# Transformer decoder layer: self-attention, cross-attention, quantized feed-forward

A Trainium2 kernel in raw Bass, and a series of changes to it. Each change is traced through the code, then its result is given.

Cross-attention runs a Python batch, a `Fori` over the middle batches and a last batch, each of 64 blocks in which PE writes scores to `ps_s`, ACT takes exponentials into the ring `probs`, and PE multiplies by `v` into `ps_pv`. `cross_schedule` spreads side work over the blocks' slots: score maxima ("mx"), DVE's "norm", and jobs that all share the one PSUM tile `ps_job`. PE writes each maximum's scores into one of two `ps_mx` tiles and DVE reduces them; `mx_done` counts the matmuls, and `mx_taken` counts the reductions and frees a tile for the matmul two later. Jobs in the slots are numbered by `job_numbers`, after 13 issued before batch 0; `job_done` counts those that PE finished and `job_taken` those that ACT or DVE emptied. After the 64 maxima of a half, DVE's `split_max` prepares `mx_split`, which an "ext" job transposes for the next use of `q2`.

## The inputs

The reference program's inputs, by name, type and shape:

~~~text
x: float32 [4, 512, 512]
ctx_2048: float32 [4, 1024, 512]
mask_BxS2_bf1: bool [4, 1024]
L0_attn_q_proj: float32 [512, 512]
L0_attn_q_bias: float32 [512]
L0_attn_k_proj: float32 [512, 512]
L0_attn_k_bias: float32 [512]
L0_attn_v_proj: float32 [512, 512]
L0_attn_v_bias: float32 [512]
L0_attn_out_proj: float32 [512, 512]
L0_attn_out_bias: float32 [512]
L0_xattn_Wq: float32 [512, 512]
L0_xattn_Wk: float32 [512, 128]
L0_xattn_Wv: float32 [512, 128]
L0_xattn_Wo: float32 [512, 512]
L0_ffn_w_gate: float32 [2048, 512]
L0_ffn_w_up: float32 [2048, 512]
L0_ffn_w_down: float32 [512, 2048]
~~~

## The kernel

This version passes the check below. Parts that the changes do not touch are left out, as marked.

~~~python
import numpy as np
import concourse.bass as bass
from concourse import mybir
from contextlib import ExitStack
F32 = mybir.dt.float32
BF16 = mybir.dt.bfloat16
U8 = mybir.dt.uint8
ACT = mybir.ActivationFunctionType
ALU = mybir.AluOpType
AX = mybir.AxisListType
P = 128
B, S, D = 4, 512, 512
S2 = 1024
H, DH = 16, 32
G = 4
HPG = H // G
I = 2048
KT = D // P
NT = S // P
KVT = S2 // P
MI = I // P
EPS = 1e-5
SCALE = DH ** -0.5
MAGIC = 1.5 * 2.0 ** 23
MASKED = -2.0 ** 100
def self_attention(nc, A, x_sb):
    with ExitStack() as ctx:
        def sb(name, shape, dt=F32):
            return ctx.enter_context(nc.sbuf_tensor("a_" + name, shape, dt))
        def sem(name):
            return ctx.enter_context(nc.semaphore("a_" + name))
# ... lines 32 to 57 left out
        ps_qkv = [ctx.enter_context(nc.psum_tensor(f"a_ps_qkv{n}", [P, D], F32)) for n in range(4)]
        ps_t = ctx.enter_context(nc.psum_tensor("a_ps_t", [P, D], F32))
        ps_o = [ctx.enter_context(nc.psum_tensor(f"a_ps_o{n}", [P, D], F32)) for n in range(2)]
# ... lines 61 to 77 left out
        ROWS = 11
        STEPS_ATT = 4 + 3 * (3 + 9)
        STEPS_LN = B * 4 + 1 + B
        NRING = len(ps_qkv)
# ... lines 82 to 93 left out
        def _(pool):
            nc.gpsimd.memset(eps[:], EPS).then_inc(eps_set, 1)
# ... lines 96 to 102 left out
            def exps(i, b):
                act.wait_ge(score_ready, (B - 1) * i + b)
                nc.scalar.activation(e[:, 0:b + 1, :], score[:, 0:b + 1, :], ACT.Exp, scale=SCALE).then_inc(exp_done, 1)
            def transposed(i):
                for b in range(B):
                    act.wait_ge(t_done, B * i + b + 1)
                    if not isinstance(i, int):
                        act.wait_ge(out_done, B * i)
                    nc.scalar.copy(cxT[:, b], ps_t[:].rearrange("p (k t) -> p k t", k=KT)).then_inc(t_taken, 1)
            def stds(i):
                if isinstance(i, int) and i == 0:
                    act.wait_ge(eps_set, 1)
                act.wait_ge(var_ready, i + 1)
                nc.scalar.activation(std[:], var[:], ACT.Sqrt, bias=eps[:, 0:1], scale=1.0 / D).then_inc(std_done, 1)
# ... lines 117 to 137 left out
        def _(pe):
            def project(i, b, first=False):
                for w in range(3):
                    n = 3 * b + w
                    if not first or n >= NRING:
                        pe.wait_ge(qkv_taken, 3 * B * i + n - NRING + 1)
                    for k in range(KT):
                        last = nc.tensor.matmul(slot(i, n), xT[:, k, b, :], w_qkv[:, k, w * D:(w + 1) * D],
                                                start=k == 0, stop=k == KT - 1)
                    last.then_inc(qkv_done, 1)
            def slot(i, n):
                return ps_qkv[n % 4][:]
            def transpose(i):
                for b in range(B):
                    pe.wait_ge(ctx_ready, B * i + b + 1)
                    if b or not (isinstance(i, int) and i == 0):
                        pe.wait_ge(t_taken, B * i + b)
                    for k in range(KT):
                        last = nc.tensor.transpose(ps_t[:, k * P:(k + 1) * P], cx[:, b, k * P:(k + 1) * P], ident[:])
                    last.then_inc(t_done, 1)
# ... lines 158 to 189 left out
        def _(dve):
            done = [0]
            start = [0]
            def link(ins):
                done[0] += 1
                ins.then_inc(step, 1)
                dve.wait_ge(step, start[0] + done[0])
            def count(ins, other):
                ins.then_inc(other, 1)
            def row(i, b, first=False):
                for w in range(3):
                    n = 3 * b + w
# ... lines 202 to 205 left out
                q, k, v = (qkv[:, w] for w in range(3))
                if not first:
                    dve.wait_ge(t_done, B * i)
                if b == 0:
                    nc.vector.tensor_copy(cx[:, 0, :], v[:, 0, :]).then_inc(ctx_ready, 1)
                    return
                n = b + 1
                pr = prod[:, 0:n, :]
# ... lines 214 to 232 left out
                dve.wait_ge(ctx_ready, B * i + b + 1)
            def norm(i):
                dve.wait_ge(xn_in, 16 * i + 16)
                for b in range(B):
# ... lines 237 to 245 left out
                nc.vector.scalar_tensor_tensor(out=var[:], in0=sq[:], scalar=D / 4.0, in1=var[:], op0=ALU.mult,
                                               op1=ALU.add).then_inc(var_ready, 1)
                link(nc.vector.tensor_scalar(mean[:], mean[:], 0.5, None, ALU.mult))
                dve.wait_ge(std_done, i + 1)
                link(nc.vector.reciprocal(rstd[:], std[:]))
                for b in range(B):
                    link(nc.vector.tensor_scalar(
                        x_sb[:, bass.ds(B * i + b, 1), :].rearrange("p o c -> p (o c)"), y[:, b, :],
                        mean[:, b:b + 1], rstd[:, b:b + 1], ALU.subtract, ALU.mult))
            dve.wait_ge(consts_in, 48)
            for b in range(B):
                row(0, b, True)
            start[0] += done[0]
            done[0] = 0
            def tile(i):
                row(i, 0)
                row(i, 1)
                norm(i - 1)
                row(i, 2)
                row(i, 3)
            tile(1)
            per = done[0]
            start0 = start[0] + per
            with dve.Fori(2, NT) as i:
                start[0] = start0 + (i - 2) * per
                done[0] = 0
                tile(i)
            start[0] = start0 + (NT - 2) * per
            done[0] = 0
            norm(NT - 1)
MASK_ROW = 9
def cross_schedule(turn):
    slots = {n: [] for n in range(BLOCKS + 1)}
    if turn != "first":
        slots[1].append(("den", G - 1, "before"))
        for t in range(NT):
            slots[4 + t].append(("out", t, "before"))
        slots[STD_SLOT + 2].append(("norm", 0, "before"))
    for m in range(MX):
        slots[MX_FROM[1] + m * MX_SPAN // MX].append(("mx", 1, m))
        if turn != "last":
            slots[MX_FROM[0] + m * MX_SPAN // MX].append(("mx", 0, m))
    slots[29].append(("ext", 1, 0))
    for u in range(G - 1):
        slots[(u + 1) * BPU + 1].append(("den", u, "now"))
    if turn != "last":
        for kind, n, at in (("T", 0, 11), ("T", 1, 12), ("T", 2, 13), ("T", 3, 14), ("Q", 0, 15), ("Q", 1, 16), ("Q", 2, 18),
                            ("Q", 3, 19), ("K", 0, 21), ("K", 1, 23), ("V", 0, 25), ("V", 1, 27)):
            slots[at].append((kind, n, 0))
        slots[60].append(("ext", 0, 0))
    else:
        slots[BLOCKS].append(("den", G - 1, "end"))
        slots[BLOCKS] += [("out", t, "end") for t in range(NT)] + [("norm", 0, "end")]
    return {n: sorted(slots[n], key=lambda j: j[0] != "mx") for n in slots}
def job_numbers(slots):
    names = [j for n in sorted(slots) for j in slots[n] if j[0] not in ("mx", "norm")]
    return {j: n for n, j in enumerate(names)}
HALF_HEADS = H // 2
BPU = 2 * KVT
BLOCKS = G * BPU
MX = HALF_HEADS * NT * 2
MX_SPAN = 24
MX_FROM = (BLOCKS // 2 + 4, 5)
STD_SLOT = 8
RING = 4
FIRST = [("T", t, 0) for t in range(NT)] + [("Q", g, 0) for g in range(G)] + [("K", c, 0) for c in range(2)] \
    + [("V", c, 0) for c in range(2)]
def cross_attention(nc, A, x_sb):
    with ExitStack() as ctx:
        def sb(name, shape, dt=F32):
            return ctx.enter_context(nc.sbuf_tensor("c_" + name, shape, dt))
        def sem(name):
            return ctx.enter_context(nc.semaphore("c_" + name))
        wq = sb("wq", [P, KT, D])
        wk = sb("wk", [P, KT, P])
        wv = sb("wv", [P, KT, P])
        wo = sb("wo", [P, KT, D])
        ident = sb("ident", [P, P])
        ident_b = sb("ident_b", [P, P], BF16)
        ones = sb("ones", [P, DH])
        eps = sb("eps", [P, 1])
        mask = sb("mask", [B, S2], U8)
        mask_b = sb("mask_b", [B, S2], BF16)
        mask_rows = nc.dram_tensor("mask_rows", [B, S2], BF16, kind="Internal").ap()
        ctxT = sb("ctxT", [P, KT, S2])
        xcur = sb("xcur", [P, NT, D])
        xT = sb("xT", [P, KT, S])
        y = xT
        full = sb("full", [P, 2, S])
        q_hi = sb("q_hi", [P, G, S], BF16)
        q_mid = sb("q_mid", [P, G, S], BF16)
        q_lo = sb("q_lo", [P, G, S], BF16)
        k_hi = sb("k_hi", [P, S2], BF16)
        k_mid = sb("k_mid", [P, S2], BF16)
        k_lo = sb("k_lo", [P, S2], BF16)
        v_next = sb("v_next", [P, KVT, P])
        v = sb("v", [P, KVT, P])
        q1 = sb("q1", [P, 2, HALF_HEADS, S], BF16)
        q2 = sb("q2", [P, 2, HALF_HEADS, S], BF16)
        k1 = sb("k1", [P, 2, 2, S2], BF16)
        k2 = sb("k2", [P, 2, 2, S2], BF16)
        probs = sb("probs", [P, RING, 2 * S])
# ... lines 348 to 350 left out
        mx_parts = sb("mx_parts", [P, NT * HALF_HEADS, 2])
        mx = sb("mx", [P, NT * HALF_HEADS])
        mx_rest = sb("mx_rest", [P, NT * HALF_HEADS])
        mx_split = sb("mx_split", [P, NT * HALF_HEADS, 3], BF16)
# ... lines 355 to 362 left out
        ps_s = [ctx.enter_context(nc.psum_tensor(f"c_ps_s{n}", [P, 2 * S], F32)) for n in range(2)]
        ps_mx = [ctx.enter_context(nc.psum_tensor(f"c_ps_mx{n}", [P, S], F32)) for n in range(2)]
        ps_pv = ctx.enter_context(nc.psum_tensor("c_ps_pv", [P, S], F32))
        ps_job = ctx.enter_context(nc.psum_tensor("c_ps_job", [P, S], F32))
# ... lines 367 to 376 left out
        max_in = [sem(f"max_in{h}") for h in range(2)]
        s_done = sem("s_done")
        exp_done = sem("exp_done")
        summed = sem("summed")
# ... lines 381 to 394 left out
        ADDS = G * (KVT - 2) * 2
        TURNS = ("first", "middle", "last")
        SLOTS = {turn: cross_schedule(turn) for turn in TURNS}
        JOBS = {turn: job_numbers(SLOTS[turn]) for turn in TURNS}
        PRE = len(FIRST) + 1
        S1_IN, S2_IN, MAX_IN, CTX_IN = 16 * (3 * HPG + 3 * 2 + 2), 16 * (3 * HPG + 3 * 2), 16 * HALF_HEADS, 32
        def turn_of(b):
            return "middle" if not isinstance(b, int) else "first" if b == 0 else "last" if b == B - 1 else "middle"
        def job(b, name):
            first, middle = len(JOBS["first"]), len(JOBS["middle"])
            before = 0 if isinstance(b, int) and b == 0 else first + middle * (b - 1)
            return before + PRE + JOBS[turn_of(b)][name]
        def projected(b, kind, n):
            return FIRST.index((kind, n, 0)) if isinstance(b, int) and b == 0 else job(b - 1, (kind, n, 0))
        def summed_group(b, u):
            if u < G - 1:
                return job(b, ("den", u, "now"))
            return job(b, ("den", u, "end")) if turn_of(b) == "last" else job(b + 1, ("den", u, "before"))
        def block_of(n):
            return n // BPU, n % BPU // 2, n % 2
        def add_of(n):
            u, kt, p = block_of(n)
            return ((KVT - 2) * 2) * u + 2 * (max(kt, 1) - 1) + p + 1
        block = ctx.enter_context(nc.Block())
        @block.sync
        def _(sp):
# ... lines 421 to 424 left out
            def load(b):
                sp.dma_start(ctxT[:], A["ctxT"][bass.ds(b, 1)].rearrange("o (k p) s -> p (o k) s", p=P)).then_inc(ctx_in, 16)
                src = x_sb[:].rearrange("p (t b) d -> p t b d", b=B)[:, :, bass.ds(b, 1), :].rearrange("p t o d -> p t (o d)")
                sp.dma_start(xcur[:], src).then_inc(ctx_in, 16)
# ... lines 429 to 443 left out
            def send_max(b, half, last=False):
                for h in range(HALF_HEADS):
                    sp.dma_start(q2[96:99, half, h, :], mx_rows[3 * h:3 * h + 3, half, :]).then_inc(max_in[half], 16)
# ... lines 447 to 456 left out
            def batch(b):
                later = not isinstance(b, int)
                last = turn_of(b) == "last"
                value = sp.snap if later else (lambda count: count)
                loads_used = value(projected(b, "V", 1) + 1)
                scores_before = value(BLOCKS * b)
                rows_1 = value(job(b, ("ext", 1, 0)) + 1)
                this = value(b)
                if not last:
                    following = value(b + 1)
                    parts_next = value(6 * b + 12)
                    scores_half = value(BLOCKS * b + BLOCKS // 2)
                    rows_0 = value(job(b, ("ext", 0, 0)) + 1)
                    sp.wait_ge(job_done, loads_used)
                    load(following)
                if later or b:
                    sp.wait_ge(s_done, scores_before)
                stack(this, 1)
                sp.wait_ge(job_taken, rows_1)
                send_max(this, 1)
                if not last:
                    sp.wait_ge(s_done, scores_half)
                    sp.wait_ge(split_ready, parts_next)
                    stack(following, 0)
# ... lines 481 to 487 left out
        def _(pool):
            nc.gpsimd.memset(q2[96:128], 0.0).then_inc(q2_zeroed, 1)
            pool.wait_ge(q2_zeroed, 1)
            def batch(b):
                for n in range(BLOCKS):
                    u, kt, p = block_of(n)
                    if kt in (0, KVT - 1):
                        continue
                    pool.wait_ge(exp_done, BLOCKS * b + n + 1)
                    to = acc[:, 2 * p:2 * p + 2, :]
                    p_new = probs[:, n % RING, :].rearrange("p (h s) -> p h s", h=2)
# ... lines 499 to 513 left out
        def _(act):
# ... lines 515 to 518 left out
            for half in range(2):
                act.dma_start(k1[96:128, half], A["k1_ext"]).then_inc(consts_in, 16)
                act.dma_start(k2[96:128, half], A["k2_ext"]).then_inc(consts_in, 16)
            def take(kind, n, at, after_copy=None, after_norms=None):
                act.wait_ge(job_done, at + 1)
                if kind == "T":
                    if n == 0 and after_norms is not None:
                        act.wait_ge(x_ready, NT * after_norms)
                    nc.scalar.copy(xT[:, :, n * P:(n + 1) * P],
                                   ps_job[:].rearrange("p (k t) -> p k t", k=KT)).then_inc(job_taken, 1)
                elif kind == "V":
                    if after_copy is not None:
                        act.wait_ge(v_ready, after_copy)
                    nc.scalar.copy(v_next[:, 4 * n:4 * n + 4, :],
                                   ps_job[:].rearrange("p (k c) -> p k c", k=4)).then_inc(job_taken, 1)
                elif kind == "ext":
                    nc.scalar.copy(mx_rows[:, n, :], ps_job[:].bitcast(BF16)[0:3 * HALF_HEADS, 0:S]).then_inc(job_taken, 1)
            def take_parts(b, kind, n, at):
# ... lines 537 to 547 left out
            def take_v(b):
                if not isinstance(b, int) or b:
                    act.wait_ge(job_taken, projected(b, "V", 1) + 1)
                nc.scalar.copy(v[:], v_next[:]).then_inc(v_ready, 1)
            def side(b, slot):
                for kind, n, m in SLOTS[turn_of(b)][slot]:
                    if kind in ("Q", "K"):
                        take_parts(b + 1, kind, n, job(b, (kind, n, m)))
                    elif kind in ("T", "V"):
                        take(kind, n, job(b, (kind, n, m)), b + 1,
                             None if isinstance(b, int) and b == 0 else b)
                    elif kind == "ext":
                        if n == 0:
                            act.wait_ge(max_in[0], MAX_IN * b + MAX_IN)
                        elif not isinstance(b, int) or b:
                            act.wait_ge(max_in[1], MAX_IN * b)
                        take(kind, n, job(b, (kind, n, m)))
            def take_group(b, u):
                act.wait_ge(pv_done, G * KVT * b + KVT * (u + 1))
                nc.scalar.copy(cT[:, u, :], ps_pv[:]).then_inc(pv_taken, 1)
# ... lines 568 to 575 left out
            def batch(b):
                for n in range(BLOCKS):
                    act.wait_ge(s_done, BLOCKS * b + n + 1)
                    if n >= RING:
                        old = n - RING
# ... lines 581 to 584 left out
                        else:
                            act.wait_ge(summed, ADDS * b + add_of(old))
                    elif turn_of(b) != "first":
                        old = n - RING
                        act.wait_ge(pv_done, G * KVT * b + old // 2 + 1)
# ... lines 590 to 594 left out
                    if n % BPU == 1 and n > BPU:
                        take_group(b, n // BPU - 1)
                    elif n == 1 and turn_of(b) != "first":
                        take_group(b - 1, G - 1)
                        take_v(b)
                    side(b, n)
                    if n == STD_SLOT and turn_of(b) != "first":
                        root(b - 1)
                if turn_of(b) == "last":
                    take_group(b, G - 1)
                    side(b, BLOCKS)
                    root(b)
            def root(b):
                act.wait_ge(var_ready, b + 1)
                nc.scalar.activation(std[:], var[:], ACT.Sqrt, bias=eps[:, 0:1], scale=1.0 / D).then_inc(std_done, 1)
# ... lines 610 to 615 left out
        def _(pe):
            def do_job(b, kind, n, at):
                if not (isinstance(at, int) and at == 0):
                    pe.wait_ge(job_taken, at)
                if kind == "T":
                    if n == 0:
                        pe.wait_ge(ctx_in, CTX_IN * b + CTX_IN)
                    for k in range(KT):
                        i = nc.tensor.transpose(ps_job[:, k * P:(k + 1) * P], xcur[:, n, k * P:(k + 1) * P], ident[:])
                elif kind == "Q":
                    for k in range(KT):
                        i = nc.tensor.matmul(ps_job[:], wq[:, k, n * P:(n + 1) * P], xT[:, k, :], start=k == 0, stop=k == KT - 1)
                elif kind == "K":
                    for k in range(KT):
                        i = nc.tensor.matmul(ps_job[:], wk[:, k, :], ctxT[:, k, n * S:(n + 1) * S],
                                             start=k == 0, stop=k == KT - 1)
                elif kind == "V":
                    for t in range(4):
                        for k in range(KT):
                            i = nc.tensor.matmul(ps_job[:, t * P:(t + 1) * P], ctxT[:, k, (4 * n + t) * P:(4 * n + t + 1) * P],
                                                 wv[:, k, :], start=k == 0, stop=k == KT - 1)
                elif kind == "ext":
                    pe.wait_ge(mx_split_ready, (2 * b + 1) if n == 0 else 2 * b + 2)
                    for t in range(NT):
                        i = nc.tensor.transpose(ps_job[:].bitcast(BF16)[0:3 * HALF_HEADS, t * P:(t + 1) * P],
                                                mx_split[:, t * HALF_HEADS:(t + 1) * HALF_HEADS, :]
                                                .rearrange("p h s -> p (h s)"), ident_b[:])
                elif kind == "den":
                    pe.wait_ge(summed, ADDS * b + (KVT - 2) * 2 * (n + 1))
                    for j in range(HPG):
                        nc.tensor.matmul(ps_job[32 * j:32 * j + 32, :], ones[:], acc[:, j, :], start=True, stop=False)
                    for j in range(HPG):
                        i = nc.tensor.matmul(ps_job[32 * j:32 * j + 32, :], ones[:],
                                             probs[:, (BPU - 2 + j // 2) % RING, (j % 2) * S:(j % 2 + 1) * S],
                                             start=False, stop=True)
                elif kind == "out":
                    if n == 0:
                        pe.wait_ge(group_ready, G * b + G)
                    for g in range(G):
                        i = nc.tensor.matmul(ps_job[:], cT[:, g, n * P:(n + 1) * P], wo[:, g, :], start=g == 0, stop=g == G - 1)
                i.then_inc(job_done, 1)
            def maxima(b, half, m):
                h, t, c = m // (2 * NT), m // 2 % NT, m % 2
                if m == 0:
                    pe.wait_ge(stack1_in[half], S1_IN * b + S1_IN)
                seq = 2 * MX * b + MX * half + m
                if m >= 2 or not (isinstance(b, int) and b == 0 and half == 0):
                    pe.wait_ge(mx_taken, seq - 1)
                nc.tensor.matmul(ps_mx[m % 2][:], q1[:, half, h, t * P:(t + 1) * P], k1[:, half, h // HPG, c * S:(c + 1) * S],
                                 start=True, stop=True).then_inc(mx_done, 1)
            def some_maxima(b, slot, first, end):
                for kind, half, m in [j for j in SLOTS[turn_of(b)][slot] if j[0] == "mx"][first:end]:
                    maxima(b if half == 1 else b + 1, half, m)
            def side(b, slot):
                for kind, n, m in SLOTS[turn_of(b)][slot]:
                    if kind not in ("mx", "norm"):
                        following = kind in ("T", "Q", "K", "V") or (kind == "ext" and n == 0)
                        of = b + 1 if following else b - 1 if m == "before" else b
                        do_job(of, kind, n, job(b, (kind, n, m)))
            def values(b, t):
                u, kt = t // KVT, t % KVT
                pe.wait_ge(exp_done, BLOCKS * b + 2 * t + 2)
                if kt == 0 and (u or not isinstance(b, int) or b):
                    pe.wait_ge(pv_taken, G * b + u)
                if kt == 0 and u == 0:
                    pe.wait_ge(v_ready, b + 1)
                for j in range(HPG):
                    i = nc.tensor.matmul(ps_pv[32 * j:32 * j + 32, :], v[:, kt, 32 * u:32 * u + 32],
                                         probs[:, (2 * t + j // 2) % RING, (j % 2) * S:(j % 2 + 1) * S],
                                         start=kt == 0, stop=kt == KVT - 1)
                i.then_inc(pv_done, 1)
            def batch(b):
                for n in range(BLOCKS):
                    u, kt, p = block_of(n)
                    half = u // 2
                    if n % (BLOCKS // 2) == 0:
                        pe.wait_ge(stack1_in[half], S1_IN * b + S1_IN)
                        pe.wait_ge(stack2_in[half], S2_IN * b + S2_IN)
                        pe.wait_ge(max_in[half], MAX_IN * b + MAX_IN)
                    if n >= 2 or not isinstance(b, int) or b:
                        pe.wait_ge(exp_done, BLOCKS * b + n - 1)
                    for jj in range(2):
                        h = (u % 2) * HPG + 2 * p + jj
                        nc.tensor.matmul(ps_s[n % 2][:, jj * S:(jj + 1) * S], k1[:, half, u % 2, kt * P:(kt + 1) * P],
                                         q1[:, half, h, :], start=True, stop=False)
                        i = nc.tensor.matmul(ps_s[n % 2][:, jj * S:(jj + 1) * S], k2[:, half, u % 2, kt * P:(kt + 1) * P],
                                             q2[:, half, h, :], start=False, stop=True)
                        if jj:
                            i.then_inc(s_done, 1)
                        some_maxima(b, n, jj, jj + 1)
                    if p == 1 and n > 1:
                        values(b, n // 2 - 1)
                    elif p == 1 and turn_of(b) != "first":
                        values(b - 1, BLOCKS // 2 - 1)
                    some_maxima(b, n, 2, None)
                    side(b, n)
                if turn_of(b) == "last":
                    values(b, BLOCKS // 2 - 1)
                    side(b, BLOCKS)
            pe.wait_ge(weights_in, 64)
            pe.wait_ge(consts_in, 16 * 8)
            pe.wait_ge(small_set, 2)
            for at, (kind, n, m) in enumerate(FIRST):
                do_job(0, kind, n, at)
            for m in range(MX):
                maxima(0, 0, m)
            do_job(0, "ext", 0, len(FIRST))
            batch(0)
            with pe.Fori(1, B - 1) as b:
                batch(b)
            batch(B - 1)
        @block.vector
        def _(dve):
            done, start = [0], [0]
            def link(ins):
                done[0] += 1
                ins.then_inc(step, 1)
                dve.wait_ge(step, start[0] + done[0])
            def split(b, kind, n):
                s = n if kind == "Q" else G + n
                hi, mid, lo = (t[:, n, :] for t in (q_hi, q_mid, q_lo)) if kind == "Q" else \
                    (t[:, n * S:(n + 1) * S] for t in (k_hi, k_mid, k_lo))
                dve.wait_ge(full_ready, 6 * b + s + 1)
                dve.wait_ge(job_taken, projected(b, kind, n) + 1)
                link(nc.vector.tensor_tensor(full[:, s % 2, :], full[:, s % 2, :], hi, ALU.subtract))
                link(nc.vector.tensor_copy(mid, full[:, s % 2, :]))
                nc.vector.tensor_tensor(lo, full[:, s % 2, :], mid, ALU.subtract).then_inc(split_ready, 1)
            def maxima(b, half, m):
                h, t, c = m // (2 * NT), m // 2 % NT, m % 2
                seq = 2 * MX * b + MX * half + m
                dve.wait_ge(mx_done, seq + 1)
                nc.vector.tensor_reduce(out=mx_parts[:, t * HALF_HEADS + h, c:c + 1], in_=ps_mx[m % 2][:], axis=AX.X,
                                        op=ALU.max).then_inc(mx_taken, 1)
            def split_max(b, half, sent=None):
                seq = 2 * MX * b + MX * half
                dve.wait_ge(mx_taken, seq + MX)
                parts = mx_split[:]
                link(nc.vector.tensor_tensor(mx[:], mx_parts[:, :, 0], mx_parts[:, :, 1], ALU.max))
                if sent is not None:
                    dve.wait_ge(job_done, sent + 1)
                link(nc.vector.tensor_scalar(parts[:, :, 0], mx[:], -1.0, None, ALU.mult))
                link(nc.vector.scalar_tensor_tensor(out=mx_rest[:], in0=mx[:], scalar=-1.0, in1=parts[:, :, 0],
                                                    op0=ALU.mult, op1=ALU.subtract))
                link(nc.vector.tensor_copy(parts[:, :, 1], mx_rest[:]))
                nc.vector.tensor_tensor(parts[:, :, 2], mx_rest[:], parts[:, :, 1], ALU.subtract).then_inc(mx_split_ready, 1)
            def group(b, u):
                at = summed_group(b, u)
                dve.wait_ge(job_done, at + 1)
                nc.vector.reciprocal(rden[:], ps_job[:]).then_inc(job_taken, 1)
                dve.wait_ge(job_taken, at + 1)
                dve.wait_ge(pv_taken, G * b + u + 1)
                nc.vector.tensor_tensor(cT[:, u, :], cT[:, u, :], rden[:], ALU.mult).then_inc(group_ready, 1)
                dve.wait_ge(group_ready, G * b + u + 1)
            def x_of(b, t):
                return x_sb[:, bass.ds(t * B + b, 1), :].rearrange("p o d -> p (o d)")
            def residual(b, t):
                at = job(b, ("out", t, "end")) if turn_of(b) == "last" else job(b + 1, ("out", t, "before"))
                dve.wait_ge(job_done, at + 1)
                nc.vector.tensor_tensor(y[:, t, :], ps_job[:], x_of(b, t), ALU.add).then_inc(job_taken, 1)
                dve.wait_ge(job_taken, at + 1)
                link(nc.vector.bn_stats(stats[:, t, :], y[:, t, :]))
            def variance(b):
# ... lines 778 to 781 left out
                nc.vector.scalar_tensor_tensor(out=var[:], in0=sq[:], scalar=D / 4.0, in1=var[:], op0=ALU.mult,
                                               op1=ALU.add).then_inc(var_ready, 1)
                link(nc.vector.tensor_scalar(mean[:], mean[:], 0.5, None, ALU.mult))
            def norm(b):
                dve.wait_ge(std_done, b + 1)
                link(nc.vector.reciprocal(rstd[:], std[:]))
                for t in range(NT):
                    nc.vector.tensor_scalar(x_of(b, t), y[:, t, :], mean[:, t:t + 1], rstd[:, t:t + 1], ALU.subtract,
                                            ALU.mult).then_inc(x_ready, 1)
                dve.wait_ge(x_ready, NT * b + NT)
            def side(b, slot):
                for kind, n, m in SLOTS[turn_of(b)][slot]:
                    if kind == "mx":
                        maxima(b if n == 1 else b + 1, n, m)
                        if m == MX - 1:
                            if n == 0:
                                split_max(b + 1, 0, job(b, ("ext", 1, 0)))
                            elif turn_of(b) == "first":
                                split_max(b, 1, PRE - 1)
                            else:
                                split_max(b, 1, job(b - 1, ("ext", 0, 0)))
                    elif kind in ("Q", "K"):
                        split(b + 1, kind, n)
                    elif kind == "den":
                        group(b - 1 if m == "before" else b, n)
                    elif kind == "out":
                        of = b - 1 if m == "before" else b
                        residual(of, n)
                        if n == NT - 1:
                            variance(of)
                    elif kind == "norm":
                        norm(b - 1 if m == "before" else b)
            def batch(b):
                for n in range(BLOCKS + 1):
                    side(b, n)
            dve.wait_ge(consts_in, 16 * 8)
# ... lines 818 to 820 left out
            for kind, n, m in FIRST:
                if kind in ("Q", "K"):
                    split(0, kind, n)
            for m in range(MX):
                maxima(0, 0, m)
            split_max(0, 0)
            start[0] += done[0]
            done[0] = 0
            batch(0)
            first = start[0] + done[0]
            per = 6 + 2 * 6 + 2 * 4 + NT
            with dve.Fori(1, B - 1) as b:
                start[0] = first + (b - 1) * per
                done[0] = 0
                batch(b)
            assert done[0] == per, done[0]
            start[0] = first + (B - 2) * per
            done[0] = 0
            batch(B - 1)
def quantize_weights(nc, A, w_sb, w_mean):
    with ExitStack() as ctx:
        def sb(name, shape, dt=F32):
            return ctx.enter_context(nc.sbuf_tensor("w_" + name, shape, dt))
        def sem(name):
            return ctx.enter_context(nc.semaphore("w_" + name))
        N = D * I // P
# ... lines 847 to 850 left out
        ps = ctx.enter_context(nc.psum_tensor("w_ps", [P, 512], F32))
# ... lines 852 to 861 left out
        def _(sp):
            for m, name in enumerate(("w_gate", "w_up", "w_down")):
                if m == 2:
                    sp.wait_ge(written, 1)
                sp.dma_start(raw[:, m % 2, :].rearrange("p (k n) -> p k n", n=A[name].shape[1]),
                             A[name].rearrange("(k p) n -> p k n", p=P)).then_inc(raw_in[m], 16)
        @block.scalar
        def _(act):
            for m in range(3):
                act.wait_ge(raw_in[m], 16)
                nc.scalar.activation(w_sb[m][:], raw[:, m % 2, :], ACT.Abs, accum_out=total[:, m:m + 1]).then_inc(summed, 1)
        @block.tensor
        def _(pe):
            pe.wait_ge(ones_set, 1)
            for m in range(3):
                pe.wait_ge(summed, m + 1)
                if m:
                    pe.wait_ge(mean_ready, m)
                nc.tensor.matmul(ps[:, 0:1], ones[:], total[:, m:m + 1], start=True, stop=True).then_inc(totalled, 1)
        @block.vector
        def _(dve):
            nc.vector.memset(ones[:], 1.0).then_inc(ones_set, 1)
            for m in range(3):
# ... lines 885 to 894 left out
                dve.wait_ge(biased, m + 1)
                nc.vector.tensor_scalar(w_sb[m][:], w, MAGIC, None, ALU.subtract).then_inc(written, 1)
def feed_forward(nc, A, x_sb, w_sb, w_mean, out):
    with ExitStack() as ctx:
        def sb(name, shape, dt=F32):
            return ctx.enter_context(nc.sbuf_tensor("f_" + name, shape, dt))
        def sem(name):
            return ctx.enter_context(nc.semaphore("f_" + name))
        TILES = NT * B
        CH = I // D
# ... lines 905 to 946 left out
        ps_g = ctx.enter_context(nc.psum_tensor("f_ps_g", [P, D], F32))
        ps_u = ctx.enter_context(nc.psum_tensor("f_ps_u", [P, D], F32))
        ps_y = ctx.enter_context(nc.psum_tensor("f_ps_y", [P, I], F32))
        ps_job = [ctx.enter_context(nc.psum_tensor(f"f_ps_job{n}", [P, D], F32)) for n in range(2)]
# ... lines 951 to 971 left out
        SMALL = 10
        block = ctx.enter_context(nc.Block())
        LAST_TURNS = 2
        def turns(engine, turn):
            turn(0)
            with engine.Fori(1, TILES // 2 - LAST_TURNS) as i:
                turn(i)
            for i in range(TILES // 2 - LAST_TURNS, TILES // 2):
                turn(i)
        FILL = 3
        BANK = {"mixed": (0, 1, 0, 1), "x": (0,), "y": (1, 0), "down": (1,)}
        def without_x(j):
            return max(0, j - (TILES - 3)) if isinstance(j, int) else 0
        def place(j, kind, n):
            has_x = not isinstance(j, int) or j + 3 < TILES
            return {"mixed": n, "x": 4, "y": 4 + has_x + n, "down": 6 + has_x}[kind]
        def job_at(j, kind, n=0):
            return FILL + 8 * j - without_x(j) + place(j, kind, n)
        def taken_at(j, kind, n=0):
            return FILL + 7 * j - without_x(j) + place(j, kind, n)
        def bank(kind, n=0):
            return ps_job[BANK[kind][n]]
# ... lines 994 to 1026 left out
                def link(ins):
                    n[0] += 1
                    ins.then_inc(rstd_step, 1)
                    pool.wait_ge(rstd_step, SMALL * j + n[0])
# ... lines 1031 to 1033 left out
                def small(out, a, b, op):
                    link(nc.gpsimd.tensor_tensor(out, a, b, op))
# ... lines 1036 to 1045 left out
            def turn(i):
                for p in range(2):
                    j = 2 * i + p
                    if not isinstance(i, int) or j + 1 < TILES:
                        stages(j + 1, 1 - p)
                    rstds(j, p)
# ... lines 1052 to 1056 left out
            def take_x(j, p, at):
                act.wait_ge(job_done, at + 1)
                if not isinstance(j, int) or j >= 2:
                    act.wait_ge(up_done, CH * (j - 1))
                nc.scalar.copy(xqT[:, p, :], bank("x")[:].bitcast(BF16)[:, 0:D]).then_inc(job_taken, 1)
            def silus(j, p, chunks=range(CH)):
                for c in chunks:
                    act.wait_ge(gate_done, CH * j + c + 1)
                    if c >= 2 or not isinstance(j, int) or j:
                        act.wait_ge(h_ready, CH * j + c - 1)
                    nc.scalar.activation(act_g[:, c % 2, :], ps_g[:], ACT.Silu,
                                         scale=gate_scale[:, p:p + 1]).then_inc(silu_done, 1)
            def take_mixed(j):
                for n in range(4):
                    act.wait_ge(job_done, job_at(j, "mixed", n) + 1)
                    if n == 0 and (not isinstance(j, int) or j):
                        act.wait_ge(had_done, 4 * j)
                    nc.scalar.copy(hT[:, n * D:(n + 1) * D], bank("mixed", n)[:]).then_inc(job_taken, 1)
            def round_y(j, p):
                act.wait_ge(scale_ready, j + 1)
                if not isinstance(j, int) or j:
                    act.wait_ge(yq_ready, j)
                nc.scalar.activation(y_rounded[:], ps_y[:], ACT.Identity, bias=magic[:, 0:1],
                                     scale=y_scale[:, p:p + 1]).then_inc(y_rounded_ready, 1)
            def take_y(j):
                for n in range(2):
                    act.wait_ge(job_done, job_at(j, "y", n) + 1)
                    if n == 0 and (not isinstance(j, int) or j):
                        act.wait_ge(job_done, job_at(j - 1, "down") + 1)
                    nc.scalar.copy(yqT[:, n * I // 2:(n + 1) * I // 2],
                                   bank("y", n)[:].bitcast(BF16)).then_inc(job_taken, 1)
# ... lines 1088 to 1107 left out
        def _(pe):
            def bank_free(j, kind, n=0):
# ... lines 1110 to 1114 left out
                else:
# ... lines 1116 to 1119 left out
                    pe.wait_ge(job_taken, taken_at(j, *before) + 1)
            def transpose_x(j, p, segment=None):
                pe.wait_ge(xq_ready, j + 1)
                if segment is not None:
# ... lines 1124 to 1198 left out
        def _(dve):
            done, start = [0], [0]
            def link(ins):
                done[0] += 1
                ins.then_inc(step, 1)
                dve.wait_ge(step, start[0] + done[0])
            def x_of(j):
                return x_sb[:, bass.ds(j, 1), :].rearrange("p o d -> p (o d)") if not isinstance(j, int) else x_sb[:, j, :]
# ... lines 1207 to 1219 left out
            def before_x(j):
                if isinstance(j, int) and j - 2 < FILL:
                    return j - 2 + 1
                return job_at(j - 5, "x") + 1
# ... lines 1224 to 1250 left out
            def quantize_y(j):
                dve.wait_ge(y_rounded_ready, j + 1)
                if not isinstance(j, int) or j:
                    dve.wait_ge(job_done, job_at(j - 1, "y", 1) + 1)
                nc.vector.tensor_scalar(yq[:], y_rounded[:], MAGIC, 127.0, ALU.subtract, ALU.min).then_inc(yq_ready, 1)
            def residual(j, p):
# ... lines 1257 to 1262 left out
                nc.vector.bn_stats(stats[:, p, :], z[:, p, :]).then_inc(stats_ready, 1)
            def norm(j, p):
                dve.wait_ge(rstd_step, SMALL * j + SMALL)
                if not isinstance(j, int) or j >= 2:
                    dve.wait_ge(stored[p], (16 * ((j - p) // 2)) if isinstance(j, int) else 8 * (j - p))
                nc.vector.tensor_scalar(res[:, p, :], z[:, p, :], mean[:, p:p + 1], rstd[:, p:p + 1], ALU.subtract,
                                        ALU.mult).then_inc(res_ready, 1)
# ... lines 1270 to 1307 left out
            PER_TURN = 2 * (4 + 1 + 5)
# ... lines 1309 to 1315 left out
def build(nc, A, out):
    with ExitStack() as ctx:
        x_sb = ctx.enter_context(nc.sbuf_tensor("x_sb", [P, NT * B, D], F32))
        self_attention(nc, A, x_sb)
        cross_attention(nc, A, x_sb)
        w_sb = [ctx.enter_context(nc.sbuf_tensor(f"w_{n}", [P, D * I // P], BF16)) for n in ("gate", "up", "down")]
        w_mean = ctx.enter_context(nc.sbuf_tensor("w_mean", [P, 3], F32))
        quantize_weights(nc, A, w_sb, w_mean)
        feed_forward(nc, A, x_sb, w_sb, w_mean, out)
def kernel(**inputs):
# ... lines 1326 to 1341 left out
    def parts(a):
        hi = a.astype(bf16)
        mid = (a - hi.astype(_np.float32)).astype(bf16)
        return hi, mid, (a - hi.astype(_np.float32) - mid.astype(_np.float32)).astype(bf16)
# ... lines 1346 to 1371 left out
    for name, a in arrays.items():
        a = _np.ascontiguousarray(a)
        maps["in_" + name] = a
        A[name] = nc.dram_tensor("in_" + name, a.shape, _mybir.dt.from_np(a.dtype), kind="ExternalInput").ap()
    out = nc.dram_tensor("out_0", (B, S, D), F32, kind="ExternalOutput").ap()
# ... lines 1377 to 1380 left out
~~~

## The check

Each version is built for the chip and then run in the instruction-level simulator with its race detector on. The run must end, and the outputs must be finite and agree with the reference within bounds. A version can fail by a data race (a PSUM bank conflict among them), a semaphore race, a deadlock, NaN or inf, wrong values, a read of memory that it has not written, or a refusal by the build. The simulator fills memory that was never written with NaN and refuses most reads of bytes that still belong to an earlier tile.

## Change 1, to the kernel above

~~~diff
--- before.py
+++ after.py
@@ -282,9 +282,9 @@
             slots[4 + t].append(("out", t, "before"))
         slots[STD_SLOT + 2].append(("norm", 0, "before"))
     for m in range(MX):
-        slots[MX_FROM[1] + m * MX_SPAN // MX].append(("mx", 1, m))
+        slots[5 + m * 23 // MX].append(("mx", 1, m))
         if turn != "last":
-            slots[MX_FROM[0] + m * MX_SPAN // MX].append(("mx", 0, m))
+            slots[BLOCKS // 2 + 4 + m * 23 // MX].append(("mx", 0, m))
     slots[29].append(("ext", 1, 0))
     for u in range(G - 1):
         slots[(u + 1) * BPU + 1].append(("den", u, "now"))
@@ -304,8 +304,6 @@
 BPU = 2 * KVT
 BLOCKS = G * BPU
 MX = HALF_HEADS * NT * 2
-MX_SPAN = 24
-MX_FROM = (BLOCKS // 2 + 4, 5)
 STD_SLOT = 8
 RING = 4
 FIRST = [("T", t, 0) for t in range(NT)] + [("Q", g, 0) for g in range(G)] + [("K", c, 0) for c in range(2)] \
@@ -663,12 +661,11 @@
                     pe.wait_ge(mx_taken, seq - 1)
                 nc.tensor.matmul(ps_mx[m % 2][:], q1[:, half, h, t * P:(t + 1) * P], k1[:, half, h // HPG, c * S:(c + 1) * S],
                                  start=True, stop=True).then_inc(mx_done, 1)
-            def some_maxima(b, slot, first, end):
-                for kind, half, m in [j for j in SLOTS[turn_of(b)][slot] if j[0] == "mx"][first:end]:
-                    maxima(b if half == 1 else b + 1, half, m)
             def side(b, slot):
                 for kind, n, m in SLOTS[turn_of(b)][slot]:
-                    if kind not in ("mx", "norm"):
+                    if kind == "mx":
+                        maxima(b if n == 1 else b + 1, n, m)
+                    elif kind != "norm":
                         following = kind in ("T", "Q", "K", "V") or (kind == "ext" and n == 0)
                         of = b + 1 if following else b - 1 if m == "before" else b
                         do_job(of, kind, n, job(b, (kind, n, m)))
@@ -700,14 +697,11 @@
                                          q1[:, half, h, :], start=True, stop=False)
                         i = nc.tensor.matmul(ps_s[n % 2][:, jj * S:(jj + 1) * S], k2[:, half, u % 2, kt * P:(kt + 1) * P],
                                              q2[:, half, h, :], start=False, stop=True)
-                        if jj:
-                            i.then_inc(s_done, 1)
-                        some_maxima(b, n, jj, jj + 1)
+                    i.then_inc(s_done, 1)
                     if p == 1 and n > 1:
                         values(b, n // 2 - 1)
                     elif p == 1 and turn_of(b) != "first":
                         values(b - 1, BLOCKS // 2 - 1)
-                    some_maxima(b, n, 2, None)
                     side(b, n)
                 if turn_of(b) == "last":
                     values(b, BLOCKS // 2 - 1)
~~~

The change issues all score-maximum matmuls of the slots from PE's `side` after `values`, drops `some_maxima`, and spreads them over 23 slots per half instead of 24. Two things are to be checked: whether PE's `side` and DVE's `side` meet the "mx" entries and jobs of each slot in compatible order, and whether each half's last maximum precedes its "ext" job at slot 29 or 60.

`cross_schedule` still sorts "mx" first, and both `side` functions walk the same `SLOTS[turn_of(b)][slot]`. In a middle batch slot 5 holds maxima 0, 1 and 2 of half 1, then "out" 1; PE issues and DVE consumes them in that order. `pe.wait_ge(mx_taken, seq - 1)` asks for the maxima up to m - 2, which stand earlier in DVE's walk and need nothing that PE issues later. "out" 1 waits for `job_taken` of "out" 0, given by DVE in slot 4.

The increment of `s_done` now follows the `jj` loop, where `i` is the second head's last score matmul. The Trainium skill's TensorE page has matmuls complete in program order, so the count covers both heads.

`63 * 23 // 64` is 22, so half 1 ends in slot 27 and half 0 in slot 58. There m = 63 triggers `split_max`, whose `sent` job is an earlier "ext". PE reaches the "ext" jobs of slots 29 and 60 with all 64 maxima of the half issued, so `mx_split_ready` arrives.

Verdict: it passes the check.

Result: the version passed the check.

## Change 2, on top of change 1

~~~diff
--- before.py
+++ after.py
@@ -296,7 +296,7 @@
     else:
         slots[BLOCKS].append(("den", G - 1, "end"))
         slots[BLOCKS] += [("out", t, "end") for t in range(NT)] + [("norm", 0, "end")]
-    return {n: sorted(slots[n], key=lambda j: j[0] != "mx") for n in slots}
+    return slots
 def job_numbers(slots):
     names = [j for n in sorted(slots) for j in slots[n] if j[0] not in ("mx", "norm")]
     return {j: n for n, j in enumerate(names)}
~~~

The change makes `cross_schedule` return each slot's entries in append order instead of with the "mx" entries first. Two things are to be checked: whether PE and DVE can both advance through slots 5 to 7 and 10, where "out" or "norm" now precedes "mx", and whether `job_numbers` still gives each job the number that matches PE's issue order.

The entries marked "before", a "den" in slot 1, the "out" of slots 4 to 7 and the "norm" of slot 10, are appended before the "mx" loop, and all others after it; slots 1 and 4 hold no "mx". So only slots 5, 6, 7 and 10 of the middle and last turns change order. In slot 5 PE's `side` issues "out" 1 and then maxima 0 to 2; DVE's `side` runs `residual` and then the three reductions over the same list. "out" 1 needs only `job_taken` of "out" 0, given in slot 4; slots 6 and 7 repeat this with "out" 2 and 3.

In slot 10 DVE's `norm` waits for `std_done`, which ACT's `root` gives after its slot 8. That needs `var_ready`, which DVE gave in slot 7, and the scores of block 8. PE passes slots 8 and 9 because DVE takes their maxima before `norm`. PE's m = 16 waits for m = 14 to be taken after `norm`, and `norm` needs nothing from PE's slot 10.

`job_numbers` drops "mx" and "norm". Slots below 64 hold at most one job each, and slot 64 holds no "mx", so every number equals its place in PE's walk.

Verdict: it passes the check.

Result: the version passed the check.

## Change 3, to the kernel above

~~~diff
--- before.py
+++ after.py
@@ -296,7 +296,7 @@
     else:
         slots[BLOCKS].append(("den", G - 1, "end"))
         slots[BLOCKS] += [("out", t, "end") for t in range(NT)] + [("norm", 0, "end")]
-    return {n: sorted(slots[n], key=lambda j: j[0] != "mx") for n in slots}
+    return slots
 def job_numbers(slots):
     names = [j for n in sorted(slots) for j in slots[n] if j[0] not in ("mx", "norm")]
     return {j: n for n, j in enumerate(names)}
~~~

The change makes `cross_schedule` return each slot's entries in append order, while PE still issues maxima through `some_maxima` ahead of `side`. Two things are to be checked: whether `job_numbers` still matches the order in which PE issues jobs, and whether in slots 5 to 7 DVE's `residual` wait on `job_done` and PE's `maxima` wait on `mx_taken` can both be met.

`job_numbers` filters out "mx" and "norm", and each slot below 64 has at most one job; slot 64 has no "mx". The numbers therefore still match the order in which PE's `side` issues jobs.

The "out" entries of slots 4 to 7 are appended before "mx", so in a batch after the first, slot 5 reads "out" 1, then maxima 0, 1 and 2 of half 1. DVE follows that list. PE does not: `some_maxima` issues all three maxima before `side` reaches "out" 1.

Take batch 1, with 3 * 64 = 192 maxima taken before slot 5. PE issues m = 0 and m = 1, whose waits are 191 and 192. For m = 2, `seq` is 128 + 64 + 2 = 194, so PE waits for `mx_taken` at 193. Only DVE's reduction of m = 0 gives that, and it stands behind `residual`. "out" 1 has number 17 + 13 + 2 = 32, so `residual` waits for `job_done` at 33. PE's "out" 1 would give it, but stands behind the m = 2 wait. PE and DVE wait for each other.

Verdict: it deadlocks.

Result: the version deadlocked.

~~~text
DeadlockException: Deadlock detected!
simulate(): machine quiescent with 7 timeline(s) still parked — deadlock:
  Core 0: PE waits for DVE, DVE waits for PE.
  The program has branches, so an instruction said to be still to come may never run.
  Core 0: PE is stuck at I-4656 (Matmult, kernel.py:664): c_mx_taken (Sem140) is 192 and must be >= 193. DVE I-7236 (TensorReduce, kernel.py:747) would add 1, but comes 5 instructions after I-10802, where DVE is stuck; 191 more instructions would add to it.
  Core 0: DVE is stuck at I-10802 (FusedRegOps, just before kernel.py:774): c_job_done (Sem136) is 32 and must be >= 33. PE I-4587 (Matmult, kernel.py:648) adds 1 on each pass of its loop, and PE is stuck in that loop at I-4656; 35 more instructions would add to it.
[cut]
~~~

## Change 4, on top of change 2

~~~diff
--- before.py
+++ after.py
@@ -661,11 +661,12 @@
                     pe.wait_ge(mx_taken, seq - 1)
                 nc.tensor.matmul(ps_mx[m % 2][:], q1[:, half, h, t * P:(t + 1) * P], k1[:, half, h // HPG, c * S:(c + 1) * S],
                                  start=True, stop=True).then_inc(mx_done, 1)
+            def some_maxima(b, slot, first, end):
+                for kind, half, m in [j for j in SLOTS[turn_of(b)][slot] if j[0] == "mx"][first:end]:
+                    maxima(b if half == 1 else b + 1, half, m)
             def side(b, slot):
                 for kind, n, m in SLOTS[turn_of(b)][slot]:
-                    if kind == "mx":
-                        maxima(b if n == 1 else b + 1, n, m)
-                    elif kind != "norm":
+                    if kind not in ("mx", "norm"):
                         following = kind in ("T", "Q", "K", "V") or (kind == "ext" and n == 0)
                         of = b + 1 if following else b - 1 if m == "before" else b
                         do_job(of, kind, n, job(b, (kind, n, m)))
@@ -702,6 +703,7 @@
                         values(b, n // 2 - 1)
                     elif p == 1 and turn_of(b) != "first":
                         values(b - 1, BLOCKS // 2 - 1)
+                    some_maxima(b, n, 2, None)
                     side(b, n)
                 if turn_of(b) == "last":
                     values(b, BLOCKS // 2 - 1)
~~~

The change takes the "mx" entries out of PE's `side` and issues them through a restored `some_maxima`, called once per block with bounds 2 and None. Two things are to be checked: whether that call together with `side` issues every "mx" entry of a slot, and whether PE's order of maxima and "out" jobs suits DVE's order over the unsorted slots.

`side` on PE now skips "mx", and the only call left in a block is `some_maxima(b, n, 2, None)`, which slices the slot's maxima from index 2. A slot that has maxima holds two or three of them: `m * 23 // MX` gives m = 0, 1 and 2 to slot 5. PE issues m = 2 there, and m = 0 and m = 1 nowhere.

In batch 0 the initial loop over `maxima(0, 0, m)` has brought both `mx_done` and `mx_taken` to 64. At slot 5 PE comes to m = 2 with `seq` = 66 and waits for `mx_taken` at 65. DVE's slot 5 starts with m = 0, `seq` = 64, and waits for `mx_done` at 65. PE's next increment of `mx_done` is the matmul behind its wait; DVE's next increment of `mx_taken` is the reduction behind its own. Neither can advance.

The order is a second fault: in later batches PE puts maxima before "out", while DVE's unsorted list in slots 5 to 7 has "out" first. The "first" schedule has no "out", so batch 0 stops before that order matters.

Verdict: it deadlocks.

Result: the version deadlocked.

~~~text
DeadlockException: Deadlock detected!
simulate(): machine quiescent with 52 timeline(s) still parked — deadlock:
  core 0 I-1252: parked on SemWait { wait: SyncWait { sync_type: semaphore, id: 137, ant_name: Some("c_job_taken"), wait_mode: sem_ge_imm, wait_value: Some(27), wait_reg: None }, receive_overhead_ns: 0 }
  core 0 I-1521: parked on SemWait { wait: SyncWait { sync_type: semaphore, id: 132, ant_name: Some("c_exp_done"), wait_mode: sem_ge_imm, wait_value: Some(7), wait_reg: None }, receive_overhead_ns: 8 }
  core 0 I-2195: parked on SemWait { wait: SyncWait { sync_type: semaphore, id: 131, ant_name: Some("c_s_done"), wait_mode: sem_ge_imm, wait_value: Some(7), wait_reg: None }, receive_overhead_ns: 4 }
[cut]
~~~
